# A change to a kernel

A Trainium2 kernel in raw Bass. Each change is traced through the code before it is run; then its result is given, and at the end why.

## The inputs

From the reference program:

~~~python
kernel_name = 'mk_adaln_d1_jaxref_r8_3c0ce7'
~~~

The reference program's inputs, by name, type and shape:

~~~text
L0_attn_hidden_states: float32 [1, 2048, 256]
L0_attn_in_proj_w: float32 [1024, 256]
L0_attn_conv_w: float32 [512, 1, 4]
L0_attn_conv_b: float32 [512]
L0_attn_x_proj_w: float32 [160, 512]
L0_attn_dt_proj_w: float32 [512, 128]
L0_attn_dt_proj_b: float32 [512]
L0_attn_A_log: float32 [512, 16]
L0_attn_D: float32 [512]
L0_attn_out_proj_w: float32 [256, 512]
L0_ffn_gate_w: float32 [64, 256]
L0_ffn_gu_w: float32 [64, 128, 256]
L0_ffn_dp_w: float32 [64, 256, 64]
L0_ffn_sh_gate_w: float32 [64, 256]
L0_ffn_sh_up_w: float32 [64, 256]
L0_ffn_sh_down_w: float32 [256, 64]
L0_ffn_sh_gate1_w: float32 [1, 256]
L0_c: float32 [1, 256]
L0_wmod: float32 [256, 1536]
~~~

## The kernel

This version passes the check below. Parts that the changes do not touch are left out, as marked.

~~~python
from contextlib import ExitStack
import concourse.bass as bass
from concourse import mybir
P = 128
def adaln_mamba_moe(nc, x_in, in_proj, conv_w, conv_b, x_proj, dt_proj, dt_b, a_log, d_skip,
                    out_proj, router, pair_w, cond, wmod, out):
    fp32 = mybir.dt.float32
    bf16 = mybir.dt.bfloat16
    i32 = mybir.dt.int32
    ALU = mybir.AluOpType
    ACT = mybir.ActivationFunctionType
    AX = mybir.AxisListType
    L, H = x_in.shape
    KH = H // P
    DB = conv_b.shape[1]
    TAPS = conv_w.shape[2]
    N = a_log.shape[2]
    R = dt_proj.shape[0]
    E = router.shape[2] - 1
    PAIRS = pair_w.shape[0]
    T = 512
    CH = L // T
    TT = T // P
# ... lines 24 to 38 left out
    ROUND = PIECES + DB
    FREE = 1
    ctx = ExitStack()
    with ctx:
        def sb(name, shape, dt=fp32):
            return ctx.enter_context(nc.sbuf_tensor(name, shape, dt))
        def sem(name):
            return ctx.enter_context(nc.semaphore(name))
# ... lines 47 to 49 left out
        w_xp = sb("w_xp", [P, DB, R + 2 * N])
        w_dt = sb("w_dt", [R, DB * P])
        b_dt = sb("b_dt", [P, DB])
        a_neg = sb("a_neg", [P, DB, N])
        d_sk = sb("d_sk", [P, DB])
        w_out = sb("w_out", [P, DB, H])
        w_rt = sb("w_rt", [P, KH, E + 1])
# ... lines 57 to 60 left out
        c_rep = sb("c_rep", [P, KH, P])
        ones = sb("ones", [P, P])
        mod_col = sb("mod_col", [P, 6 * KH])
        ga_row = sb("ga_row", [P, 1, H])
        gb_col = sb("gb_col", [P, KH])
        gb_tmp = sb("gb_tmp", [P, KH])
        x_tok = [sb(f"x_tok{i}", [P, TT, H]) for i in range(3)]
        x_norm = sb("x_norm", [P, TT, H])
        x_norm_in = sb("x_norm_in", [P, TT, H])
        x_mid = [sb(f"x_mid{i}", [P, TT, H]) for i in range(2)]
# ... lines 71 to 87 left out
        ga_tmp = z_gate[:, 0:1, 0:H]
# ... lines 89 to 95 left out
        w_down = sb("w_down", [P, SLOTS, H])
# ... lines 97 to 113 left out
        bank = [ctx.enter_context(nc.psum_tensor(f"bank{i}", [P, T], fp32)) for i in range(8)]
        gate_ps, up_ps, out_ps = bank[0:2], bank[2], bank[4:6]
        b_ps = bank[3]
        b_ps_first = bank[5]
# ... lines 118 to 128 left out
        def da_bank(p, i, c, e):
            if in_seam(p, i, c, e):
                return bank[5] if p == 1 else bank[3]
            if p == 0:
                return bank[6 + e]
            return bank[1] if i == 0 and e == 0 else bank[6]
# ... lines 135 to 138 left out
        def piece_bank(index):
            if index < PIECES:
                b = (index - KH) % DB if index < KH + DB else index - KH - DB - 1
                return bank[(6, 7, 2, 3)[b]] if KH <= index < KH + DB or KH + DB < index < PIECES - 1 \
                    else bank[5 if index in (1, PIECES - 1) else 4]
            if index < ROUND + PIECES:
                return bank[4]
            return bank[4] if index % ROUND >= PIECES and index % 2 else bank[7]
        def reads(done):
            c, rest = divmod(done, ROUND)
            return c * (PIECES - DB) + min(rest, KH) + max(min(rest, PIECES) - KH - DB, 0)
        def pieces_in_flight(index):
            return 1 if index > ROUND + PIECES and index % ROUND > PIECES else 0
        logits_ps, w_ps = bank[3], bank[5]
        after_logits = logits_ps[:, 0:TT * (E + 1)].rearrange("p (t e) -> p t e", e=E + 1)
        e_val, sh_th = after_logits[:, :, 0:E], after_logits[:, :, E:E + 1]
# ... lines 155 to 160 stand in the diff
        dve_setup = sem("dve_setup")
        dve_setup_steps = sem("dve_setup_steps")
        silu_c_th = sem("silu_c_th")
        silu_c_rep = sem("silu_c_rep")
        mod_ready = sem("mod_ready")
        setup_done = sem("setup_done")
        w_out_gated = sem("w_out_gated")
        zeros_ready = sem("zeros_ready")
        a_ready = sem("a_ready")
        x_arrived = sem("x_arrived")
        x_free = sem("x_free")
        dve_pre = sem("dve_pre")
        dve_post = sem("dve_post")
        xn_ready = sem("xn_ready")
        xn2_ready = sem("xn2_ready")
        xn2T_ready = sem("xn2T_ready")
        piece_ready = sem("piece_ready")
# ... lines 178 to 218 left out
        stored = sem("stored")
        gated = sem("gated")
        attn_ready = sem("attn_ready")
        logits_ready = sem("logits_ready")
        negmax_ready = sem("negmax_ready")
        e_val_ready = sem("e_val_ready")
        wtok_ready = sem("wtok_ready")
        wT_ready = sem("wT_ready")
        w_fm_ready = sem("w_fm_ready")
        w_written = sem("w_written")
        block = ctx.enter_context(nc.Block())
        def wait_alone(eng, signal, value):
            eng.wait_ge(signal, value)
            eng.sem_inc(waits_passed, 1)
        SA, CA, GA, SB, CB, GB = range(6)
        def col(j, k):
# ... lines 235 to 241 stand in the diff
            return slice(0, SH) if is_shared(j) else slice(0, P)
        def at_quarters(eng, p, quarter, piece):
            for k in range(QUARTERS):
                quarter(k // SLOTS, k % SLOTS)
                piece(k)
        @block.sync
        def _(sp):
            sp.sem_inc(stored, FREE)
            sp.dma_start(c_col[:], cond).then_inc(cond_in, 16)
            sp.dma_start(x_tok[0][:], x_in[0:T, :].rearrange("(t p) h -> p t h", p=P)).then_inc(x_arrived, 16)
            for k in range(KH):
# ... lines 253 to 267 stand in the diff
                    .then_inc(x_arrived, 16)
            def write_bc(c):
                sp.wait_ge(piece_read, KH + 2 if c == 0 else reads(c * ROUND + PIECES))
                sp.dma_start(bc_dram[c % 2], bc_low[:]).then_inc(bc_written, 16)
            def load_b(p, i, hf):
                before, body = (p - 1, BODIES - 1) if isinstance(i, int) and i == 0 else (p, i - 1)
                if before > 0 and b_in_psum(before, body):
                    wait_alone(sp, b_ps_ready, b_copies(before, body, hf))
                else:
                    wait_alone(sp, dbu_done[hf], (i + p * BODIES) * 2 + FREE)
                sp.dma_start(b_rep[:, hf, :], bc_dram[p % 2][bass.ds(i * HALVES + hf, 1), :].to_broadcast([P, T])) \
                    .then_inc(b_arrived[hf], 16)
            def load_c(p, i, hf):
                wait_alone(sp, prod_done[hf], (i + p * BODIES) * SLOTS + FREE)
                sp.dma_start(c_repl[:, hf, :],
                             bc_dram[p % 2][bass.ds(i * HALVES + hf + N, 1), :].to_broadcast([P, T])) \
                    .then_inc(c_arrived[hf], 16)
            def load_gate_up(m, j, s):
                if not isinstance(j, int) or j >= SLOTS:
                    sp.wait_ge(up_ready, j - SLOTS + m * PAIRS + 1)
                elif m > 0:
                    sp.wait_ge(up_ready, m * PAIRS - (SLOTS - j) % SLOTS)
                else:
                    sp.wait_ge(conv_ready, 2 * DB)
                sp.dma_start(w_gu[:, s, :], pair_w[bass.ds(j, 1), :, 0:GU].rearrange("a p n -> (a p) n")) \
                    .then_inc(gu_arrived[s], 16)
            def load_down(m, j, s, before):
                wait_alone(sp, pair_done[s], m * LOADS[s] + before + FREE)
                sp.dma_start(w_down[:, s, :], pair_w[bass.ds(j, 1), :, GU:].rearrange("a p n -> (a p) n")) \
                    .then_inc(down_arrived[s], 16)
            def load_routing(m, j, s):
                for e in range(2):
                    sp.dma_start(w_rep[64 * e:64 * e + 64, s, :],
                                 w_dram[m % 2][bass.ds(j * 2 + e, 1), :].to_broadcast([64, T])) \
                        .then_inc(wrep_arrived[s], 16)
            def store(m):
                sp.wait_ge(out_ready, (m + 1) * (TT // 2))
# ... lines 305 to 310 stand in the diff
                scan, moe = p < CH, p > 0
                if p == 0:
                    sp.wait_ge(bc_written, 16)
                if p + 2 < CH:
                    load_x(p + 2)
                def quarter(i, c):
                    loaded = p > 0 and i == 0
                    if scan and c == 0 and not loaded:
                        load_b(p, i, 1)
                    elif scan and c == 2 and not (isinstance(i, int) and i == BODIES - 1):
                        load_b(p, i + 1, 0)
                    if moe and isinstance(i, int) and i == 1 and c == 0:
                        sp.wait_ge(w_written, 16 * (m + 1))
                        for j in range(SLOTS):
                            load_routing(m, j, j)
                    if scan and c % 2 == 0 and not loaded:
                        load_c(p, i, c // 2)
# ... lines 328 to 333 left out
                def piece(k):
                    if k == 26 and p + 1 < CH:
                        write_bc(p + 1)
                    if moe:
# ... lines 338 to 342 left out
                        elif k == 2 and m >= 1:
                            store(m - 1)
                        elif SLOTS < k < 2 * SLOTS:
# ... lines 346 to 349 left out
                at_quarters(sp, p, quarter, piece)
                if p + 1 < CH:
                    sp.wait_ge(bc_written, 16 * (p + 2))
# ... lines 353 to 362 left out
            sp.wait_ge(stored, 16 * CH + FREE)
            sp.wait_ge(w_written, 16 * CH)
            sp.wait_ge(bc_written, 16 * CH)
        @block.gpsimd
        def _(pool):
# ... lines 368 to 373 left out
            def make_dtu(p):
                if p > 0:
                    for signal in dbu_done:
                        pool.wait_ge(signal, p * QUARTERS // HALVES + FREE)
                for half in range(1 if p == 0 else 0, 2):
                    blocks = slice(2 * half, 2 * half + 2)
                    pool.wait_ge(dt_ready, p * DB + 2 * half + 2)
                    nc.gpsimd.tensor_tensor(dtu[:, blocks, :], dt[p % 2][:, blocks, :], u[:, blocks, :],
                                            ALU.mult).then_inc(dtu_ready, 1)
# ... lines 383 to 389 left out
                    d = 2 * r + e
                    pool.wait_ge(scan_done, g * 2 * SLOTS + 2 * c + e + 1 + 2 * FREE)
                    nc.gpsimd.tensor_tensor(prod[:, r, e, :], states[:, hf, d, :], c_repl[:, hf, :],
                                            ALU.mult).then_inc(prod_done[hf], 1)
                    if d == DB - 1:
                        nc.gpsimd.tensor_copy(carry[:, :, bass.ds(i * HALVES + hf, 1)],
                                              states[:, hf, :, T - 1:T]).then_inc(carry_saved[hf], 1)
                    if p > 0:
                        pool.wait_ge(y_started, p)
                        pool.wait_ge(prod_done[hf], g * SLOTS + d + 1 + FREE)
                        nc.gpsimd.tensor_tensor(y[:, d, :], y[:, d, :], prod[:, r, e, :],
                                                ALU.add).then_inc(acc_done, 1)
            def shared_inputs(i):
                pool.wait_ge(b_arrived[1], (i + 1) * 16)
                pool.wait_ge(scan_done, i * 2 * SLOTS + 2 * FREE)
                nc.gpsimd.tensor_tensor(d_bu_shared[:], dtu[:, 2:4, :],
                                        b_rep[:, 1:2, :].to_broadcast([P, 2, T]), ALU.mult) \
# ... lines 407 to 421 stand in the diff
                    if c == 1:
                        shared_inputs(i)
                    quarter(0, i, c)
            for i in range(SHARED, BODIES):
                for c in range(SLOTS):
                    quarter(0, i, c)
            for p in range(1, CH):
                make_dtu(p)
                for i in range(BODIES):
                    for c in range(SLOTS):
                        quarter(p, i, c)
        @block.scalar
        def _(sca):
            sca.wait_ge(cond_in, 16 * (KH + 1))
            nc.scalar.activation(c_th[:], c_col[:], ACT.Tanh, scale=0.5).then_inc(silu_c_th, 1)
            sca.wait_ge(dve_setup, 1)
            def modulate(dst, ps, cj, sj, k, done):
                nc.scalar.activation(dst[:, k, :], ps[:], ACT.Identity, bias=col(sj, k), scale=col(cj, k)) \
                    .then_inc(done, 1)
            def gate_piece(p, k):
                if 1 <= k < 1 + DB:
# ... lines 443 to 447 left out
                    sca.wait_ge(piece_ready, index + 1)
                    nc.scalar.activation(tmp_c[:, b, :], piece_bank(index)[:], ACT.Tanh, scale=0.5) \
                        .then_inc(z_ready, 1)
            def pre_piece(c, k):
                first = c * ROUND
# ... lines 453 to 456 left out
                for b in range(DB):
                    _, tap_slot, _, tanh_slot, _ = conv_slots(c, b)
                    ps = piece_bank(first + KH + b)
# ... lines 460 to 462 left out
                for b in range(DB):
                    _, tap_slot, _, tanh_slot, _ = conv_slots(c, b)
                    ps = piece_bank(first + KH + b)
                    if k == tap_slot:
                        sca.wait_ge(piece_ready, first + KH + b + 1)
# ... lines 468 to 472 left out
                if 6 <= k < 6 + KH:
                    index = first + k - 6
                    sca.wait_ge(piece_ready, index + 1)
                    modulate(h_attn, piece_bank(index), CA, SA, k - 6, piece_read)
                elif k == 18:
                    index = first + KH + DB
                    sca.wait_ge(piece_ready, index + 1)
                    nc.scalar.activation(dt_low[:], piece_bank(index)[:], ACT.Copy).then_inc(piece_read, 1)
                elif 20 <= k < 20 + DB:
                    b = k - 20
                    index = first + KH + DB + 1 + b
                    sca.wait_ge(piece_ready, index + 1)
                    nc.scalar.activation(dt[c % 2][:, b, :], piece_bank(index)[:], ACT.Identity,
                                         bias=b_dt[:, b:b + 1]).then_inc(piece_read, 1)
                elif k == 25:
                    index = first + PIECES - 1
                    if c > 0:
                        sca.wait_ge(bc_written, 16 * c)
                    sca.wait_ge(piece_ready, index + 1)
# ... lines 492 to 499 left out
            def start_y(p):
                sca.wait_ge(gated, p * DB)
                sca.wait_ge(u_ready, (p + 1) * DB)
                for b in range(DB):
                    last = nc.scalar.activation(y[:, b, :], u[:, b, :], ACT.Copy, scale=d_sk[:, b:b + 1])
                last.then_inc(y_started, 1)
            def decay(p, i, c, e):
# ... lines 507 to 509 left out
                nc.scalar.activation(da_bank(p, i, c, e)[:], dt[p % 2][:, d, :], ACT.Exp,
                                     scale=a_neg[:, d, bass.ds(i * HALVES + c // 2, 1)]).then_inc(da_ready, 1)
# ... lines 512 to 518 left out
            def pair_tanh(m, j, q):
# ... lines 520 to 522 left out
                nc.scalar.activation(act[rows, q, :], gate_ps[q][rows, :], ACT.Tanh, scale=0.5).then_inc(th_ready, 1)
# ... lines 524 to 528 left out
            def router(p, k):
# ... lines 530 to 536 left out
                elif k == 2:
# ... lines 538 to 543 left out
            def first_chunk():
                def take_conv(b):
                    ps = piece_bank(KH + b)
                    sca.wait_ge(piece_ready, KH + b + 1)
# ... lines 548 to 556 left out
                for kh in range(KH):
                    sca.wait_ge(piece_ready, kh + 1)
                    modulate(h_attn, piece_bank(kh), CA, SA, kh, piece_read)
                take_conv(0)
                take_conv(1)
                sca.wait_ge(weights_in, NLOAD)
                nc.scalar.activation(a_neg[:], a_neg[:], ACT.Exp).then_inc(a_ready, 1)
# ... lines 564 to 569 left out
                sca.wait_ge(piece_ready, KH + DB + 1)
                nc.scalar.activation(dt_low[:], piece_bank(KH + DB)[:], ACT.Copy).then_inc(piece_read, 1)
                sca.wait_ge(piece_ready, KH + DB + 2)
                nc.scalar.activation(bc_low[:], piece_bank(PIECES - 1)[0:2 * N, :], ACT.Copy).then_inc(piece_read, 1)
                for b in range(DB):
                    sca.wait_ge(piece_ready, KH + DB + 2 + b + 1)
                    nc.scalar.activation(dt[0][:, b, :], piece_bank(KH + DB + 1 + b)[:], ACT.Softplus,
                                         bias=b_dt[:, b:b + 1]).then_inc(dt_ready, 1)
# ... lines 578 to 581 left out
            for p in range(CH + 1):
# ... lines 583 to 590 left out
                def quarter(i, c):
                    if scan and moe and i == 0:
                        if c == 0:
                            decay(p, 0, 2, 1)
                        elif c == 1:
                            decay(p, 0, 3, 0)
                            decay(p, 0, 3, 1)
                        elif c == 3:
# ... lines 599 to 606 left out
                def piece(k):
# ... lines 608 to 611 left out
                    if moe:
                        router(m, k)
# ... lines 614 to 635 left out
                if scan:
                    for k in range(KH):
                        sca.wait_ge(xn2T_ready, p * KH + k + 1)
                        modulate(h_moe, bank[6 + k], CB, SB, k, moe_ready)
# ... lines 640 to 648 left out
        def _(dve):
            v = nc.vector
            def steps(counted, base):
                count = [base]
                def step(ins):
                    ins.then_inc(counted, 1)
                    count[0] += 1
                def sync():
                    dve.wait_ge(counted, count[0])
                return step, sync
            step, sync = steps(dve_setup_steps, 0)
            pre_step, pre_sync = steps(dve_pre, 0)
            post_step, post_sync = steps(dve_post, 0)
            def norm_stats(step, sync, src, first):
                for t in range(TT):
                    step(v.bn_stats(stats[:, first + t, :], src[:, t, :]))
                sync()
                for t in range(TT):
                    step(v.bn_aggr(mean_var[:, first + t, :], stats[:, first + t, :]))
                sync()
            def norm_root(step, sync, first, end):
                cols = slice(first, end)
                step(v.tensor_scalar(var_eps[:, cols], mean_var[:, cols, 1], EPS, None, ALU.add))
                sync()
                step(v.tensor_scalar(newton[:, cols].bitcast(i32), var_eps[:, cols].bitcast(i32), 1, None,
                                     ALU.arith_shift_right))
                sync()
                step(v.tensor_scalar(rstd[:, cols].bitcast(i32), newton[:, cols].bitcast(i32), -1.0, float(0x5F3759DF),
                                     ALU.mult, ALU.add))
                sync()
                for _ in range(3):
                    step(v.tensor_tensor(newton[:, cols], rstd[:, cols], rstd[:, cols], ALU.mult))
                    sync()
                    step(v.scalar_tensor_tensor(newton[:, cols], newton[:, cols], -0.5, var_eps[:, cols],
                                                ALU.mult, ALU.mult))
                    sync()
                    step(v.scalar_tensor_tensor(rstd[:, cols], newton[:, cols], 1.5, rstd[:, cols],
                                                ALU.add, ALU.mult))
                    sync()
            def norm_apply(dst, src, first, ready):
                for t in range(TT):
                    last = v.tensor_scalar(dst[:, t, :], src[:, t, :], mean_var[:, first + t, 0:1],
                                           rstd[:, first + t:first + t + 1], ALU.subtract, ALU.mult)
                last.then_inc(ready, 1)
            def setup():
# ... lines 694 to 698 left out
                step(v.memset(carry[:], 0.0))
                step(v.memset(u_raw[:, :, T:T + TAPS - 1], 0.0))
                step(v.memset(w_tok[:], 0.0))
                step(v.memset(ones[:], 1.0))
                dve.wait_ge(silu_c_th, 1)
                step(v.scalar_tensor_tensor(c_col[:], c_th[:], 1.0, c_col[:], ALU.add, ALU.mult))
                sync()
                step(v.tensor_scalar(c_col[:], c_col[:], 0.5, None, ALU.mult))
                sync()
                for k in range(KH):
                    last = v.tensor_scalar(c_rep[:, k, :], ones[:], c_col[:, k:k + 1], None, ALU.mult)
                last.then_inc(silu_c_rep, 1)
            def setup_attention():
                dve.wait_ge(mod_ready, 1)
                v.tensor_copy(mod_col[:, SA * KH:SA * KH + KH], gate_ps[0][:, SA * KH:SA * KH + KH])
                step(v.tensor_scalar(mod_col[:, CA * KH:CA * KH + KH], gate_ps[0][:, CA * KH:CA * KH + KH],
                                     1.0, None, ALU.add))
                sync()
                dve.wait_ge(conv_in, 16 * 3)
                step(v.tensor_scalar(w_conv[:], w_conv[:], 0.5, None, ALU.mult))
                step(v.tensor_scalar(b_conv[:], b_conv[:], 0.5, None, ALU.mult))
                sync()
                dve.sem_inc(dve_setup, 1)
            def setup_rest():
                dve.wait_ge(a_ready, 1)
                dve.wait_ge(ident_ready, 2)
                for b in range(DB):
                    step(v.tensor_scalar(d_diag[:, b, :], ident[:], d_sk[:, b:b + 1], None, ALU.mult))
                step(v.tensor_scalar(a_neg[:], a_neg[:], -1.0, None, ALU.mult))
                dve.wait_ge(mod_ready, 2)
                step(v.tensor_copy(mod_col[:, SB * KH:], gate_ps[0][:, SB * KH:6 * KH]))
                step(v.tensor_copy(ga_row[:, 0, :], gate_ps[1][:, 0:H]))
                sync()
                step(v.tensor_scalar(mod_col[:, CB * KH:CB * KH + KH], mod_col[:, CB * KH:CB * KH + KH],
                                     1.0, None, ALU.add))
                g_col = mod_col[:, GB * KH:GB * KH + KH]
                for g, tmp, dst in ((ga_row[:], ga_tmp, ga_row[:]), (g_col, gb_tmp[:], gb_col[:])):
                    step(v.tensor_scalar(tmp, g, 0.0, 2.0, ALU.is_ge, ALU.mult))
                    sync()
                    step(v.scalar_tensor_tensor(dst, g, -1.0, g, ALU.mult, ALU.max))
                    sync()
                    step(v.tensor_scalar(dst, dst, 0.25, None, ALU.max))
                    sync()
                    step(v.scalar_tensor_tensor(dst, tmp, -1.0, dst, ALU.add, ALU.mult))
                sync()
                dve.sem_inc(setup_done, 1)
            def gate_piece(p, k):
                if 1 <= k < 1 + DB:
                    b = k - 1
                    dve.wait_ge(z_ready, p * DB + b + 1)
# ... lines 749 to 751 left out
            def pre_piece(c, k):
# ... lines 753 to 759 left out
                for b in range(DB):
                    _, _, conv_slot, _, u_slot = conv_slots(c, b)
                    ps = piece_bank(c * ROUND + KH + b)
                    if k == conv_slot and c != 1:
                        dve.wait_ge(tap_ready, c * DB + b + 1)
                        for tap in range(TAPS - 1):
                            ins = v.scalar_tensor_tensor(ps[:], u_raw[:, b, tap:tap + T], w_conv[:, b, tap:tap + 1],
                                                         ps[:], ALU.mult, ALU.add)
                            if tap < TAPS - 2:
                                pre_step(ins)
                                pre_sync()
                            else:
                                ins.then_inc(conv_ready, 1)
            def inputs(p, i, c):
# ... lines 774 to 785 left out
                elif r == 0:
# ... lines 787 to 806 left out
            def pair_gate(m, j, q):
                dve.wait_ge(th_ready, j + m * PAIRS + 1)
                rows = rows_of(j)
                v.scalar_tensor_tensor(act[rows, q, :], act[rows, q, :], 1.0, gate_ps[q][rows, :], ALU.add, ALU.mult) \
                    .then_inc(act_ready, 1)
            def pair_up(m, j, q):
# ... lines 813 to 815 left out
                up = gate_ps[q][SH:2 * SH, :] if is_shared(j) else up_ps[:]
                v.tensor_tensor(gate_ps[q][rows, :], act[rows, q, :], up, ALU.mult).then_inc(product_ready, 1)
            def pair_weigh(m, j, s, arrivals):
# ... lines 819 to 824 left out
                v.tensor_tensor(inter[rows, q, :], gate_ps[q][rows, :], w_rep[rows, s, :], ALU.mult).then_inc(inter_ready, 1)
            def finish(m):
                x = x_mid[m % 2]
                for k in range(TT // 2):
                    dve.wait_ge(oT_ready, m * (TT // 2) + k + 1)
                    v.tensor_tensor(x[:, 2 * k:2 * k + 2, :], x[:, 2 * k:2 * k + 2, :],
                                    out_t_ps[k][:].rearrange("p (t h) -> p t h", h=H), ALU.add) \
                        .then_inc(out_ready, 1)
            def gating(p):
# ... lines 834 to 838 left out
                for b in range(DB):
                    v.scalar_tensor_tensor(tmp_c[:, b, :], bank[b][:] if p == 0 else y[:, b, :], 0.5,
                                           z_gate[:, b, :], ALU.mult, ALU.mult).then_inc(gated, 1)
            def next_stats(c):
                dve.wait_ge(xn_ready, c)
                dve.wait_ge(x_arrived, (c + 1) * 16)
                norm_stats(post_step, post_sync, x_tok[c % 3], TT)
            def residual(p):
# ... lines 847 to 849 left out
                for k in range(TT // 2):
                    tiles = slice(2 * k, 2 * k + 2)
                    dve.wait_ge(attn_ready, p * (TT // 2) + k + 1)
                    v.tensor_tensor(x[:, tiles, :], bank[6 + k][:].rearrange("p (t h) -> p t h", h=H),
                                    x_tok[p % 3][:, tiles, :], ALU.add).then_inc(x_free, 1)
# ... lines 855 to 861 left out
                norm_root(post_step, post_sync, 0, 2 * TT if p + 2 < CH else TT)
                norm_apply(x_norm, x, 0, xn2_ready)
            def router(p, k):
# ... lines 865 to 877 left out
                elif k == 1:
# ... lines 879 to 895 left out
            def first_chunk():
                def conv(b):
                    dve.wait_ge(tap_ready, b + 1)
                    ps = piece_bank(KH + b)
                    for tap in range(TAPS - 1):
                        ins = v.scalar_tensor_tensor(ps[:], u_raw[:, b, tap:tap + T], w_conv[:, b, tap:tap + 1],
                                                     ps[:], ALU.mult, ALU.add)
                        if tap < TAPS - 2:
                            pre_step(ins)
                            pre_sync()
                        else:
                            ins.then_inc(conv_ready, 1)
                def silu(b):
                    dve.wait_ge(u_th_ready, b + 1)
                    v.scalar_tensor_tensor(u[:, b, :], tmp_b[:, b, :], 1.0, piece_bank(KH + b)[:], ALU.add, ALU.mult) \
                        .then_inc(u_ready, 1)
                dve.wait_ge(dve_setup_steps, 4)
                v.tensor_copy(u_raw[:, :, 0:TAPS - 1], u_raw[:, :, T:T + TAPS - 1]).then_inc(hist_saved, 1)
                dve.wait_ge(x_arrived, 16)
                norm_stats(pre_step, pre_sync, x_tok[0], TT)
# ... lines 916 to 921 stand in the diff
                    silu(b - 2)
# ... lines 923 to 937 stand in the diff
                scan, moe = p < CH, p > 0
                m = p - 1
                def quarter(i, c):
                    pair = moe and not (isinstance(i, int) and i == 0)
                    j = (i - 1) * SLOTS + c
                    if not moe:
                        inputs(p, i, c)
                        if i > 0 or c > 0:
                            beside(i * SLOTS + c - 1)
                        unit(p, i, c, 0)
                        unit(p, i, c, 1)
                    elif not scan:
                        if pair:
                            pair_gate(m, j, c % 2)
                            pair_up(m, j, c % 2)
                            pair_weigh(m, j, c, i)
                    elif i == 0:
# ... lines 955 to 957 left out
                        elif c < SLOTS - 1:
# ... lines 959 to 964 left out
                    else:
# ... lines 966 to 973 left out
                        elif not (isinstance(i, int) and i == BODIES - 1):
# ... lines 975 to 980 left out
                def beside(k):
                    if moe:
                        router(m, k)
# ... lines 984 to 1011 left out
                for j in late[3:4]:
                    late_pair(m, j)
                if p + 1 < CH:
                    unit(p + 1, 0, 1, 0)
                for j in late[4:]:
                    late_pair(m, j)
                if p + 2 < CH:
                    dve.wait_ge(piece_ready, (p + 1) * ROUND + KH)
                    norm_apply(x_norm_in, x_tok[(p + 2) % 3], TT, xn_ready)
            finish(CH - 1)
        @block.tensor
        def _(pe):
            mm = nc.tensor.matmul
            def setup():
                for signal in pair_done + summed:
                    pe.sem_inc(signal, FREE)
                pe.wait_ge(zeros_ready, 1)
                keep_busy(bank[7], 8)
# ... lines 1030 to 1036 stand in the diff
                    mm(ps[:], zeros_bf[:, 0:P], zeros_bf[:], start=True, stop=True)
            def modulation(first, end):
                for j in range(first * KH, end * KH):
                    for k in range(KH):
                        last = mm(gate_ps[0][:, j:j + 1], wmod_sb(k)[:, j * P:(j + 1) * P], c_rep[:, k, 0:1],
                                  start=(k == 0), stop=(k == KH - 1))
                return last
            def modulation_rows():
                modulation(GB, 6)
                for k in range(KH):
                    last = mm(gate_ps[1][:, 0:H], c_rep[:, k, :], wmod_sb(k)[:, GA * H:(GA + 1) * H],
                              start=(k == 0), stop=(k == KH - 1))
                last.then_inc(mod_ready, 1)
            def piece_free(index):
                done = index - pieces_in_flight(index)
                if done <= 0:
                    return
                c, last = divmod(done - 1, ROUND)
                if KH <= last < KH + DB:
                    pe.wait_ge(u_ready, c * DB + last - KH + 1)
                elif last >= PIECES:
                    pe.wait_ge(z_read, c * DB + last - PIECES + 1)
                else:
                    pe.wait_ge(piece_read, reads(done))
            def in_proj_piece(index, b):
                piece_free(index)
                for kh in range(KH):
                    last = mm(piece_bank(index)[:], w_in[:, kh, b * P:(b + 1) * P], h_attn[:, kh, :],
                              start=(kh == 0), stop=(kh == KH - 1))
                last.then_inc(piece_ready, 1)
# ... lines 1067 to 1069 left out
            def pre_piece(c, k):
                first = c * ROUND
                if 5 <= k < 5 + KH:
                    kh = k - 5
                    index = first + kh
                    piece_free(index)
                    pe.wait_ge(xn_ready, c + 1)
                    for t in range(TT):
                        last = nc.tensor.transpose(piece_bank(index)[:, t * P:(t + 1) * P],
                                                   x_norm_in[:, t, kh * P:(kh + 1) * P], ident[:])
                    last.then_inc(piece_ready, 1)
                for b in range(DB):
                    if k == conv_slots(c, b)[0]:
                        if b == 0:
                            pe.wait_ge(piece_read, reads(first + KH))
                            pe.wait_ge(conv_in, 16 * 3)
                        in_proj_piece(first + KH + b, b)
                    if c == 1 and k == conv_slots(c, b)[2]:
                        pe.wait_ge(tap_ready, c * DB + b + 1)
                        pe.wait_ge(diag_ready, DB * (TAPS - 1))
                        for tap in range(TAPS - 1):
                            last = mm(piece_bank(first + KH + b)[:], conv_diag(b, tap), u_raw[:, b, tap:tap + T],
                                      start=False, stop=(tap == TAPS - 2), skip_group_check=True)
                        last.then_inc(conv_ready, 1)
                if k in (17, 23):
                    index = first + (KH + DB if k == 17 else PIECES - 1)
                    piece_free(index)
                    rows = slice(0, R) if k == 17 else slice(R, R + 2 * N)
                    dst = piece_bank(index)[:] if k == 17 else piece_bank(index)[0:2 * N, :]
                    for b in range(DB):
                        pe.wait_ge(u_ready, c * DB + b + 1)
                        last = mm(dst, w_xp[:, b, rows], u[:, b, :], start=(b == 0), stop=(b == DB - 1))
                    last.then_inc(piece_ready, 1)
                elif 19 <= k < 19 + DB:
                    b = k - 19
                    index = first + KH + DB + 1 + b
                    piece_free(index)
                    pe.wait_ge(piece_read, reads(first + KH + DB + 1))
                    mm(piece_bank(index)[:], w_dt[:, b * P:(b + 1) * P], dt_low[:], start=True, stop=True) \
                        .then_inc(piece_ready, 1)
            def gate(m, j, s, arrivals):
# ... lines 1111 to 1118 left out
                if is_shared(j):
                    for half, done in ((slice(0, T // 2), gate_ready), (slice(T // 2, T), up_ready)):
                        for k in range(KH):
                            last = mm(gate_ps[q][:, half], w_gu[:, s, k * 2 * P:k * 2 * P + P], h_moe[:, k, half],
# ... lines 1123 to 1125 left out
                for k in range(KH):
                    last = mm(gate_ps[q][:], w_gu[:, s, k * 2 * P:k * 2 * P + P], h_moe[:, k, :],
                              start=(k == 0), stop=(k == KH - 1))
                last.then_inc(gate_ready, 1)
            def up(m, j, s):
# ... lines 1131 to 1134 left out
                for k in range(KH):
                    last = mm(up_ps[:], w_gu[:, s, k * 2 * P + P:(k + 1) * 2 * P], h_moe[:, k, :],
                              start=(k == 0), stop=(k == KH - 1))
                last.then_inc(up_ready, 1)
            def down(m, j, s, arrivals):
# ... lines 1140 to 1143 left out
                for k in range(KH):
                    last = mm(out_ps[k][:], w_down[rows, s, k * P:(k + 1) * P], inter[rows, s % 2, :],
# ... lines 1146 to 1150 left out
            def open_sums(banks):
                for ps in banks:
                    mm(ps[:], zeros_bf[:, 0:P], zeros_bf[:], start=True, stop=False, skip_group_check=True)
            def sum_states(i, c):
                hf, r = c // 2, c % 2
                pe.wait_ge(prod_done[hf], i * SLOTS + 2 * r + 2 + FREE)
                for e in range(2):
                    last = mm(bank[2 * r + e][:], ident[:], prod[:, r, e, :], start=False, stop=False,
                              skip_group_check=True)
                last.then_inc(summed[r], 1)
            def out_transposes(m):
                pe.wait_ge(ofm_ready, (m + 1) * KH)
                for t in range(TT):
                    for k in range(KH):
                        last = nc.tensor.transpose(out_t_ps[t // 2][:, (t % 2) * H + k * P:(t % 2) * H + (k + 1) * P],
# ... lines 1166 to 1170 left out
            def attn_out(p):
                if p == 0:
                    pe.wait_ge(w_out_gated, 1)
                for half in range(2):
                    for b in range(DB):
                        pe.wait_ge(gated, p * DB + b + 1)
                        for t in (2 * half, 2 * half + 1):
                            last = mm(bank[6 + half][:, (t % 2) * H:(t % 2 + 1) * H],
                                      tmp_c[:, b, t * P:(t + 1) * P], w_out[:, b, :],
                                      start=(b == 0 and t % 2 == 0), stop=(b == DB - 1), skip_group_check=True)
                    last.then_inc(attn_ready, 1)
            def norm_transposes(p):
                pe.wait_ge(xn2_ready, p + 1)
                for k in range(KH):
                    for t in range(TT):
                        last = nc.tensor.transpose(bank[6 + k][:, t * P:(t + 1) * P],
                                                   x_norm[:, t, k * P:(k + 1) * P], ident[:])
                    last.then_inc(xn2T_ready, 1)
            def router_logits(p):
# ... lines 1190 to 1192 left out
                for t in range(TT):
                    for kh in range(KH):
                        last = mm(logits_ps[:, t * (E + 1):(t + 1) * (E + 1)],
                                  h_moe[:, kh, t * P:(t + 1) * P], w_rt[:, kh, :],
                                  start=(kh == 0), stop=(kh == KH - 1))
                last.then_inc(logits_ready, 1)
            def router(p, k):
                if k == 2:
                    pe.wait_ge(wtok_ready, p + 1)
                    for t in range(TT):
                        last = nc.tensor.transpose(w_ps[0:E + 2, t * P:(t + 1) * P], w_tok[:, t, :], ident[:])
                    last.then_inc(wT_ready, 1)
            def late_down(m, j):
                down(m, j, j % SLOTS, j // SLOTS + 1)
            def late_gate_up(m, j):
                gate(m, j, j % SLOTS, j // SLOTS + 1)
                up(m, j, j % SLOTS)
            def first_chunk():
                def project(b, rows, dst):
                    return mm(dst, w_xp[:, b, rows], u[:, b, :], start=(b == 0), stop=(b == DB - 1))
                for kh in range(KH):
                    pe.wait_ge(xn_ready, 1)
                    for t in range(TT):
# ... lines 1216 to 1221 stand in the diff
                    for kh in range(KH):
# ... lines 1223 to 1228 stand in the diff
                for b in range(DB):
                    pe.wait_ge(u_ready, b + 1)
                    low_done = project(b, slice(0, R), low)
                    if b == DB - 1:
                        low_done.then_inc(piece_ready, 1)
# ... lines 1234 to 1243 stand in the diff
                        .then_inc(piece_ready, 1)
                    if b == 1:
                        pe.wait_ge(piece_read, KH + 2)
                        pe.wait_ge(dve_setup_steps, 4)
                        mm(b_bank(0)[:], ones[0:1, :], bc_low[0:1, :], start=True, stop=True).then_inc(b_ps_ready, 1)
            setup()
            first_chunk()
            pe.wait_ge(setup_done, 1)
            pe.wait_ge(piece_read, KH + 2 + DB)
            for b in range(DB):
                mm(bank[b][:], d_diag[:, b, :], u[:, b, :], start=True, stop=False, skip_group_check=True)
            for p in range(CH + 1):
                scan, moe = p < CH, p > 0
                m = p - 1
                def quarter(i, c):
                    if moe and not (isinstance(i, int) and i == 0):
# ... lines 1260 to 1264 left out
                def piece(k):
                    if moe:
# ... lines 1267 to 1273 left out
                        router(m, k)
                        if k == 1:
                            keep_busy(w_ps, 6)
                        elif k == SLOTS:
# ... lines 1278 to 1281 left out
                            if not scan:
                                keep_busy(bank[7], 14)
# ... lines 1284 to 1290 left out
                if not moe:
                    sum_states(BODIES - 1, SLOTS - 1)
                    keep_busy(bank[4], 14)
# ... lines 1294 to 1306 left out
                if not moe:
                    keep_busy(bank[4], 24)
# ... lines 1309 to 1318 left out
def kernel(**inputs):
# ... lines 1320 to 1329 left out
    E, I2, H = gu.shape
    inner = I2 // 2
    gate = _np.concatenate([gu[:, :inner], a["L0_ffn_sh_gate_w"][None], a["L0_ffn_sh_up_w"][None]])
    up = _np.concatenate([gu[:, inner:], _np.zeros((2, inner, H), gu.dtype)])
    down = _np.concatenate([dp, a["L0_ffn_sh_down_w"][None], _np.zeros((1, H, inner), dp.dtype)])
    pairs = (E + 2) // 2
    def lhs(w):
        return w.reshape(pairs, 128, H // 128, 128).transpose(0, 3, 2, 1)
    gate_up = _np.stack([lhs(gate), lhs(up)], axis=3).reshape(pairs, 128, -1)
    downs = down.transpose(0, 2, 1).reshape(pairs, 128, H)
    arrays = {
        "x_in": _np.ascontiguousarray(a["L0_attn_hidden_states"].reshape(-1, H)),
# ... lines 1342 to 1344 left out
        "x_proj": rows(a["L0_attn_x_proj_w"].T),
        "dt_proj": _np.ascontiguousarray(a["L0_attn_dt_proj_w"].T),
        "dt_b": cols(a["L0_attn_dt_proj_b"]),
        "a_log": rows(a["L0_attn_A_log"]),
        "d_skip": cols(a["L0_attn_D"]),
        "out_proj": rows(a["L0_attn_out_proj_w"].T),
        "router": rows(_np.concatenate([a["L0_ffn_gate_w"], a["L0_ffn_sh_gate1_w"]]).T),
        "pair_w": _np.ascontiguousarray(_np.concatenate([gate_up, downs], axis=2)),
        "cond": cols(a["L0_c"].reshape(-1)),
        "wmod": rows(a["L0_wmod"]),
# ... lines 1355 to 1363 left out
~~~

## The check

Each version is built for the chip and then run in the instruction-level simulator with its race detector on. The run must end, and the outputs must be finite and agree with the reference within bounds. A version can fail by a data race, a semaphore race, a deadlock, NaN or inf, wrong values, a read of memory that it has not written, or a refusal by the build. The simulator fills memory that was never written with NaN and refuses most reads of bytes that still belong to an earlier tile. The race detector takes semaphore waits and drains, with what follows from them, as order. Queue order serves between TensorE's matmuls and transposes, except in the row-tile case below; on another engine it does not order a compute instruction's write after an earlier compute instruction's read, whatever the distance. It also counts as data races, when nothing orders them, two engines on one PSUM bank and 32-partition quadrant, reads included; two matmuls from different row tiles of one tiling mode into one bank and quadrant; and two Pool instructions in which different Q7 cores both read or both write the same 16 partitions, the cores being counted from each operand's start partition. A wait on an engine's compute instruction covers its earlier compute instructions. Most reads of SBUF or PSUM bytes last written under another tensor's name are refused, padding included.

## Change 1, to the kernel above

~~~diff
--- before.py
+++ after.py
@@ -155,6 +155,7 @@
         out_t_ps = (bank[0], bank[2])
         cond_in = sem("cond_in")
         conv_in = sem("conv_in")
+        mod_in = sem("mod_in")
         weights_in = sem("weights_in")
         waits_passed = sem("waits_passed")
         ident_ready = sem("ident_ready")
@@ -235,7 +236,7 @@
             return mod_col[:, j * KH + k:j * KH + k + 1]
         def wmod_sb(k):
             return (y, dtu)[k][:].rearrange("p d t -> p (d t)")[:, 0:6 * H]
-        NLOAD = 16 * (KH + 7)
+        NLOAD = 16 * 7
         def is_shared(j):
             return isinstance(j, int) and j == PAIRS - 1
         def rows_of(j):
@@ -253,15 +254,10 @@
                 sp.dma_start(wmod_sb(k)[:, 0:2 * H], wmod[:, k, 0:2 * H]).then_inc(cond_in, 16)
             for dst, src in [(w_conv, conv_w), (b_conv, conv_b), (w_in, in_proj)]:
                 sp.dma_start(dst[:], src).then_inc(conv_in, 16)
-            for dst, src in [(w_xp, x_proj), (w_dt, dt_proj), (b_dt, dt_b), (a_neg, a_log), (d_sk, d_skip)]:
-                sp.dma_start(dst[:], src).then_inc(weights_in, 16)
             for k in range(KH):
-                sp.dma_start(wmod_sb(k)[:, 2 * H:], wmod[:, k, 2 * H:]).then_inc(weights_in, 16)
-            for dst, src in [(w_out, out_proj), (w_rt, router)]:
-                sp.dma_start(dst[:], src).then_inc(weights_in, 16)
+                sp.dma_start(wmod_sb(k)[:, 2 * H:], wmod[:, k, 2 * H:]).then_inc(mod_in, 16)
             def load_x(c):
-                if c >= 2:
-                    sp.wait_ge(x_arrived, c * 16)
+                sp.wait_ge(x_arrived, c * 16)
                 if c >= 3:
                     sp.wait_ge(x_free, (c - 2) * (TT // 2))
                 sp.dma_start(x_tok[c % 3][:], x_in[bass.ts(c, T), :].rearrange("(t p) h -> p t h", p=P)) \
@@ -305,6 +301,9 @@
                 sp.dma_start(out[bass.ts(m, T), :].rearrange("(t p) h -> p t h", p=P), x_mid[m % 2][:]) \
                     .then_inc(stored, 16)
             load_x(1)
+            for dst, src in [(w_xp, x_proj), (w_dt, dt_proj), (b_dt, dt_b), (a_neg, a_log), (d_sk, d_skip),
+                             (w_out, out_proj), (w_rt, router)]:
+                sp.dma_start(dst[:], src).then_inc(weights_in, 16)
             write_bc(0)
             for p in range(CH + 1):
                 m = p - 1
@@ -407,15 +406,16 @@
                     .then_inc(dbu_shared, 1)
             pool.wait_ge(ident_ready, 2)
             pool.wait_ge(dve_setup, 1)
+            pool.wait_ge(xn_ready, 2)
             for b in range(DB):
                 for tap in range(TAPS - 1):
                     nc.gpsimd.tensor_scalar(conv_diag(b, tap), ident[:], w_conv[:, b, tap:tap + 1], None, ALU.mult) \
                         .then_inc(diag_ready, 1)
+            make_dtu(0)
             pool.wait_ge(setup_done, 1)
             pool.wait_ge(weights_in, NLOAD)
             nc.gpsimd.tensor_tensor(w_out[:], w_out[:], ga_row[:].to_broadcast([P, DB, H]), ALU.mult) \
                 .then_inc(w_out_gated, 1)
-            make_dtu(0)
             pool.wait_ge(dtu_ready, 1)
             for i in range(SHARED):
                 for c in range(SLOTS):
@@ -916,6 +916,12 @@
                 norm_root(pre_step, pre_sync, TT, 2 * TT)
                 norm_apply(x_norm_in, x_tok[0], TT, xn_ready)
                 setup_attention()
+                dve.wait_ge(xn_ready, 1)
+                dve.wait_ge(x_arrived, 2 * 16)
+                norm_stats(pre_step, pre_sync, x_tok[1], TT)
+                norm_root(pre_step, pre_sync, TT, 2 * TT)
+                dve.wait_ge(piece_ready, KH)
+                norm_apply(x_norm_in, x_tok[1], TT, xn_ready)
                 conv(0)
                 conv(1)
                 for b in range(2, DB):
@@ -923,15 +929,9 @@
                     conv(b)
                 silu(DB - 2)
                 silu(DB - 1)
-                dve.wait_ge(xn_ready, 1)
-                dve.wait_ge(x_arrived, 2 * 16)
-                norm_stats(pre_step, pre_sync, x_tok[1], TT)
                 setup_rest()
-                norm_root(pre_step, pre_sync, TT, 2 * TT)
                 dve.wait_ge(dt_ready, 2)
                 v.tensor_tensor(dtu[:, 0:2, :], dt[0][:, 0:2, :], u[:, 0:2, :], ALU.mult).then_inc(dtu_first, 1)
-                dve.wait_ge(piece_ready, KH)
-                norm_apply(x_norm_in, x_tok[1], TT, xn_ready)
             setup()
             first_chunk()
             for p in range(CH + 1):
@@ -1030,7 +1030,9 @@
                 pe.wait_ge(cond_in, 16 * (KH + 1))
                 pe.wait_ge(silu_c_rep, 1)
                 modulation(SA, GA).then_inc(mod_ready, 1)
-                keep_busy(bank[7], 8)
+                keep_busy(bank[7], 4)
+                pe.wait_ge(mod_in, 16 * KH)
+                modulation(CB, CB + 1)
                 pe.wait_ge(ident_ready, 2)
             def keep_busy(ps, count):
                 for _ in range(count):
@@ -1216,6 +1218,7 @@
                         last = nc.tensor.transpose(piece_bank(kh)[:, t * P:(t + 1) * P],
                                                    x_norm_in[:, t, kh * P:(kh + 1) * P], ident[:])
                     last.then_inc(piece_ready, 1)
+                modulation(SB, SB + 1)
                 pe.wait_ge(piece_read, KH)
                 pe.wait_ge(conv_in, 16 * 3)
                 for b in range(DB):
@@ -1223,6 +1226,7 @@
                         last = mm(piece_bank(KH + b)[:], w_in[:, kh, b * P:(b + 1) * P], h_attn[:, kh, :],
                                   start=(kh == 0), stop=(kh == KH - 1))
                     last.then_inc(piece_ready, 1)
+                modulation_rows()
                 pe.wait_ge(weights_in, NLOAD)
                 pe.wait_ge(dve_setup, 1)
                 low, bc = piece_bank(KH + DB)[:], piece_bank(PIECES - 1)[0:2 * N, :]
@@ -1234,10 +1238,6 @@
                     bc_done = project(b, slice(R, R + 2 * N), bc)
                     if b == DB - 1:
                         bc_done.then_inc(piece_ready, 1)
-                    elif b < DB - 2:
-                        modulation(SB + b, SB + b + 1)
-                    else:
-                        modulation_rows()
                 pe.wait_ge(piece_read, KH + 1)
                 for b in range(DB):
                     mm(piece_bank(KH + DB + 1 + b)[:], w_dt[:, b * P:(b + 1) * P], dt_low[:], start=True, stop=True) \
~~~

### Trace

**Step 1. The hunks in order.**
- `mod_in = sem("mod_in")`: a new semaphore.
- `NLOAD = 16 * 7`: the `weights_in` total falls from 16*(KH+7) to 112.
- SP: the `wmod[:, k, 2 * H:]` loads into `y`/`dtu` now raise `mod_in`. The seven weight loads move after `load_x(1)`. `load_x` now always waits on `x_arrived`.
- Pool: a new `pool.wait_ge(xn_ready, 2)` before `conv_diag`, and `make_dtu(0)` moves ahead of `setup_done`.
- DVE: chunk 1 norm work (`stats`, `mean_var`, `rstd`, `x_norm_in`) moves to just after `setup_attention()`.
- PE setup: `keep_busy(bank[7], 4)`, a wait on `mod_in`, then `modulation(CB, CB + 1)` into `gate_ps[0]`.
- PE first_chunk: `modulation(SB, SB + 1)` goes after the transposes and `modulation_rows()` after in_proj. The old calls inside the projection loop go.

**Step 2. Semaphore totals.** The weights list holds w_xp, w_dt, b_dt, a_neg, d_sk, w_out and w_rt, which is seven DMAs of 16, so 112 equals `NLOAD`. Each wait therefore needs the full total. `mod_in` receives KH DMAs of 16, and PE waits for `16 * KH`, again the full total. No partial count is relied upon, so this closes.

**Step 3. SP order and deadlock.** `load_x(1)` now waits for `x_arrived >= 16`, which the `x_tok[0]` DMA, already issued, supplies. The weights then go out with no further wait, before `write_bc(0)` blocks on `piece_read`. The ACT wait on `weights_in` before the `a_neg` Exp can thus be met. On DVE, the new `piece_ready >= KH` needs only the KH transposes on PE, which wait for `xn_ready >= 1`, raised before `setup_attention()`. PE's `piece_read >= KH` needs ACT `modulate`, which needs `dve_setup`, raised inside `setup_attention()` and so before the new DVE waits. The cycle does not close.

**Step 4. DVE chunk 1 norm.** Does it overwrite statistics still being read? `dve.wait_ge(xn_ready, 1)` covers the chunk 0 `norm_apply` that reads `mean_var` and `rstd`. `dve.wait_ge(x_arrived, 2 * 16)` covers the load of `x_tok[1]`; since 32 is the total of the first two loads and SP waits for 32 before issuing `load_x(2)`, the 32 cannot be a mixture. `x_norm_in` is rewritten only after `piece_ready >= KH`, which covers every transpose reading it. These lines close it.

**Step 5. Pool `make_dtu(0)` before `setup_done`.** `dtu` still holds wmod for k = 1, so is the last matmul reading it finished? For p = 0 the loop runs half = 1 only, and `pool.wait_ge(dt_ready, 4)` comes first. ACT raises the fourth `dt_ready` after waiting for `piece_ready` from the `w_dt` matmuls, which PE issues after `modulation_rows()`. Matmuls complete in program order, so wmod has been read by then. The DVE write of `dtu[:, 0:2, :]` waits for `dt_ready >= 2` by the same chain. Closed.

**Step 6. `modulation(CB, CB + 1)` in PE setup.** It writes `gate_ps[0][:, j:j + 1]`, j from 4*KH to 5*KH-1. `gate_ps` is `bank[0:2]`, so this is bank[0], and the stationary slice is P columns wide, so all four quadrants are written. Who else touches bank[0] at that time?

DVE `setup_attention` does, right after `dve.wait_ge(mod_ready, 1)`:
`v.tensor_copy(mod_col[:, SA * KH:...], gate_ps[0][:, SA * KH:...])` and the `tensor_scalar` reading `gate_ps[0][:, CA * KH:...]`.

`mod_ready` becomes 1 on the last matmul of `modulation(SA, GA)`, which covers j = 0 to 2*KH-1. The CB matmuls come after that increment in PE's queue, so the DVE wait says nothing about them. The DVE reads are therefore not after the CB writes.

Are the CB writes after the DVE reads? PE's waits so far are `zeros_ready`, `cond_in`, `silu_c_rep` and `mod_in`. `silu_c_rep` is raised in DVE `setup()`, before `first_chunk` and so before the reads. `cond_in` and `mod_in` are raised by SP DMAs issued without a wait on DVE: the SP lines ahead of them hold no wait. `zeros_ready` was met before `modulation(SA, GA)` itself, so it cannot follow a read that waits on that modulation. The four `keep_busy` matmuls on bank[7] are time only, not order.

**Step 7. Do different columns help?** The columns are disjoint (SA, CA against CB), so the bytes do not collide. The Trainium skill's PSUM page says that a TensorE write and a VectorE read of one bank and quadrant at once is a `PSUM_COLLISION`, disjoint columns included, and that the guard must be by bank × quadrant. The check counts the same pair as a data race. In the version before, every later modulation came after `pe.wait_ge(dve_setup, 1)`, which follows the reads through `sync()` and `dve.sem_inc(dve_setup, 1)`. The new call has moved ahead of that wait. The suspicion stands.

**Step 8. `modulation(SB, SB + 1)`.** Before it PE has waited for `xn_ready >= 1`, raised by `norm_apply`, which precedes `setup_attention()` on DVE. That does not cover the bank[0] reads either, and `pe.wait_ge(piece_read, KH)` comes only afterwards. This is a second unordered pair on bank[0].

**Step 9. `modulation_rows()`.** It comes after `piece_read >= KH`. ACT raised those only after `sca.wait_ge(dve_setup, 1)`, so the DVE reads are finished. Its own reader, `setup_rest`, waits for `mod_ready >= 2`, raised at its end. The in_proj pieces sit in banks 6, 7, 2 and 3, away from banks 0 and 1. Closed.

**Step 10. Weighing.** Counts, deadlock and buffer reuse hold up on the printed lines. The fault is PE writing bank[0] for CB, and again for SB, with nothing ordering it against DVE's `setup_attention` reads of the same bank. The lack of order holds on any schedule, whatever the timing. The values would otherwise stay right, as the columns differ. The forecast is a report of a data race on PSUM bank 0 between PE and DVE.

Verdict before the run: it fails with a data race (chance of passing: 4 in 100).

### Result

The version failed with a data race.

~~~text
PsumBankConflict: PSUM bank conflict (core 0): PE WRITE(bank0) and the earlier DVE READ(bank0) both use PSUM bank 0, partitions 0-31, and nothing orders them: the earlier instruction is DVE instruction #36 and engine PE is only synchronized with DVE instructions through #9.
Prior Instruction I-4206 : DVE TensorScalarPtr out=[dt.float32@mod_col_set+2:[[12, 128], [1, 2]]] in=[dt.float32@bank0_set+2:[[512, 128], [1, 2]], 1] op0=AluOpType.add reverse0=False op1=AluOpType.bypass reverse1=False apply_transpose=False is_tensor_scalar_addr=False is_scalar_tensor_tensor=False is_tensor_tensor_scan=False negate_second_output=False  update:S[dve_setup_steps]++1
Current Instruction I-7215 :  PE Matmult wait:S[mod_in]>=32 out=[dt.float32@bank0_set+8:[[512, 128], [1, 1]]] in=[dt.float32@c_rep_set:[[256, 128], [1, 1]], dt.float32@y_set+1024:[[2048, 128], [1, 128]]] start_tensor_calc=True stop_tensor_calc=False tile_size=(128, 128) tile_position=(0, 0) 
~~~

## Trying a fix

Step 6 found it: with KH = 2, PE's write at `bank0_set+8` is `modulation(CB, CB + 1)`, waiting on `mod_in` for 32, and DVE #36, reading `bank0_set+2`, is the CA `tensor_scalar`. PE knows DVE only through #9. One wait also orders step 8's SB call.

~~~diff
--- before.py
+++ after.py
@@ -1033,4 +1033,5 @@
                 keep_busy(bank[7], 4)
                 pe.wait_ge(mod_in, 16 * KH)
+                pe.wait_ge(dve_setup, 1)
                 modulation(CB, CB + 1)
                 pe.wait_ge(ident_ready, 2)
~~~

`dve_setup` rises only after `sync()` has covered both bank 0 reads, so the CB matmuls and, later in the same queue, the SB matmuls follow them. DVE reaches that increment needing from PE only the first `mod_ready`, already issued, so no cycle closes. The count of 1 is the whole total. A second fault hidden behind the first, in left-out lines such as the storage of `conv_diag`, is the remaining risk. Chance of passing: 88 in 100.

The patched version passed the check.

The run confirms that `pe.wait_ge(dve_setup, 1)` removes the race; the patched version was not run on a chip. It cures the fault but adds more order than needed: the CB matmuls and chunk 0 transposes now also wait for `conv_in` and the scaling of `w_conv` and `b_conv`. Moving the wait and the CB call below the transposes, still ahead of the SB call, would spare the transposes that wait, though not the CB matmuls, which need it; this was not run.

## Why change 1 failed

The bank rule of the Trainium skill's PSUM page, enforced by the check, decides this: a TensorE write and a VectorE read must not meet in one bank and quadrant, even at different columns. Before the change the SB, CB and GB calls in the projection loop sat behind `pe.wait_ge(dve_setup, 1)`.

A chip is exposed too: by that page an overlap raises `PSUM_COLLISION` and can give the reader wrong data. Whether the dummy matmuls and the DMA wait happen to separate the two was not run.

The trace in hindsight. Step 6 decided it and step 7 supplied the rule. Step 8's second pair is not named by the message, and the printed lines do not settle it: step 8 does not mention PE's earlier `pe.wait_ge(ident_ready, 2)`, whose producer is in left-out lines. The repair's wait orders that pair either way. Step 10's remark that the values would stay right holds only where the accesses do not overlap: on a chip a colliding read can be spoiled at other columns. The patched version keeps the order of loads, the moved norm work and `make_dtu(0)`, so its pass agrees with steps 2 to 5 as far as the check goes.

To carry over. When matmuls are hoisted above a semaphore wait, check every read and write by VectorE or ScalarE in the same PSUM bank and 32-partition quadrants, at any column: a semaphore raised by an earlier matmul does not hold back the later ones. Waiting before the hoisted matmuls for a semaphore raised only once those accesses are complete (here `sync()` covers them before `dve.sem_inc(dve_setup, 1)`) restores the order; check what else that wait delays in the same queue.
